# A change to a kernel

A Trainium2 kernel in raw Bass. Each change is traced through the code before it is run; then its result is given, and at the end why.

## The inputs

From the reference program:

~~~python
kernel_name = 'mk_dlrm_tower_d1_rec_r8_4e9ac8'
~~~

The reference program's inputs, by name, type and shape:

~~~text
dense_ctx: float32 [2048, 16]
ids: int32 [2048, 39]
tbl_0: float32 [1250, 16]
tbl_1: float32 [1250, 16]
tbl_2: float32 [12500, 16]
tbl_3: float32 [1250, 16]
tbl_4: float32 [125000, 16]
tbl_5: float32 [1000, 16]
tbl_6: float32 [1250, 16]
tbl_7: float32 [1250, 16]
tbl_8: float32 [125000, 16]
tbl_9: float32 [1250, 16]
tbl_10: float32 [1250, 16]
tbl_11: float32 [1250, 16]
tbl_12: float32 [1000, 16]
tbl_13: float32 [1250, 16]
tbl_14: float32 [1250, 16]
tbl_15: float32 [12500, 16]
tbl_16: float32 [1000, 16]
tbl_17: float32 [12500, 16]
tbl_18: float32 [1250, 16]
tbl_19: float32 [12500, 16]
tbl_20: float32 [1250, 16]
tbl_21: float32 [1250, 16]
tbl_22: float32 [12500, 16]
tbl_23: float32 [1250, 16]
tbl_24: float32 [12500, 16]
tbl_25: float32 [125000, 16]
tbl_26: float32 [12500, 16]
tbl_27: float32 [125000, 16]
tbl_28: float32 [125000, 16]
tbl_29: float32 [1000, 16]
tbl_30: float32 [12500, 16]
tbl_31: float32 [1250, 16]
tbl_32: float32 [1000, 16]
tbl_33: float32 [1250, 16]
tbl_34: float32 [125000, 16]
tbl_35: float32 [12500, 16]
tbl_36: float32 [1000, 16]
tbl_37: float32 [1250, 16]
tbl_38: float32 [1250, 16]
W_top1: float32 [272, 512]
b_top1: float32 [512]
W_top2: float32 [512, 256]
b_top2: float32 [256]
W_top3: float32 [256, 1]
L0_rec_w0: float32 [39, 39, 128]
L0_rec_w1: float32 [39, 64, 128]
L0_rec_w2: float32 [39, 64, 128]
L0_rec_b0: float32 [128]
L0_rec_b1: float32 [128]
L0_rec_b2: float32 [128]
~~~

## The kernel

This version passes the check below. Lines that stand in the diff are not repeated here, as marked.

~~~python
from contextlib import ExitStack
import concourse.bass as bass
import concourse.mybir as mybir
import numpy as np
B, F, D = 2048, 39, 16
S, H = 128, 64
N = B * D
CB = 32
CN = CB * D
CHUNKS = B // CB
GB = 128
GATHERS = B // GB
PER_GATHER = GB // CB
SHIFTS = (F + 1) // 2
JT = 3
T0 = -(-SHIFTS // JT)
LAST0 = (SHIFTS - JT * (T0 - 1)) * F
# ... lines 18 to 49 stand in the diff
        bt2 = [cols_sb[:, 7 + i:8 + i] for i in range(2)]
        wt3 = [cols_sb[:, 9 + i:10 + i] for i in range(2)]
        ids_sb = [sb(f"ids{i}", [GB, F], i32) for i in range(2)]
        rows_sb = [sb(f"rows{i}", [GB, F * D]) for i in range(2)]
# ... lines 54 to 82 stand in the diff
        last_summed = sem("last_summed")
        hidden1_done = sem("hidden1_done")
        hidden1_relu = sem("hidden1_relu")
        hidden2_done = sem("hidden2_done")
        hidden2_relu = sem("hidden2_relu")
# ... lines 88 to 113 stand in the diff
            def load_ids(t, p):
                sp.dma_start(ids_sb[p][:, :], ids[bass.ds(t * GB, GB), :]).then_inc(ids_loaded[p], 16)
            def store_rows(t, p, uses):
                sp.wait_ge(gathered[p], uses * F * 16)
                src = rows_sb[p][:, :].rearrange("b (f d) -> b f d", d=D)
                dst = x0_dram.rearrange("f (b d) -> b f d", d=D)[bass.ds(t * GB, GB), :, :]
                sp.dma_start(dst[:, 0:F, :], src).then_inc(stored[p], 16)
                sp.dma_start(dst[:, F:XROWS, :], src[:, 0:XROWS - F, :]).then_inc(stored[p], 16)
            def load_pairs(c):
                col = x0_dram[:, bass.ds(c * CN, CN)]
                for jj in range(JT):
                    n = (SHIFTS - jj + JT - 1) // JT
                    at = slice(jj * F, (jj + 1) * F)
                    sp.dma_start(xa[at, :], col[0:F, :]).then_inc(x0_loaded, 16)
                    step = col.ap[0][0]
                    shifted = bass.AP(tensor=col.tensor, offset=col.offset + jj * step,
                                      ap=[[step, F], [JT * step, n], [1, CN]])
                    sp.dma_start(xb[at, 0:n, :], shifted).then_inc(x0_loaded, 16)
            def load_fields(c, p):
                col = x0_dram[:, bass.ds(c * CN, CN)]
                step = col.ap[0][0]
                for hh in range(2):
                    n = (F + 1 - hh) // 2
# ... lines 137 to 249 stand in the diff
            for m in range(B // MB):
                dve.wait_ge(y_done, m + 1)
# ... lines 252 to 284 stand in the diff
                    k = n1 * m + j
                    if k >= 2:
                        pe.wait_ge(hidden1_relu, k - 1)
# ... lines 288 to 294 stand in the diff
                              stop=True).then_inc(hidden1_done, 1)
                pe.wait_ge(hidden1_relu, n1 * (m + 1))
# ... lines 297 to 303 stand in the diff
                if m:
                    pe.wait_ge(y_copied, m)
                for i in range(n2):
                    mm = pe.matmul(mlp[2][0:1, :], wt3[i], h2[:, i, :], start=i == 0, stop=i == n2 - 1)
                mm.then_inc(y_done, 1)
# ... lines 309 to 365 stand in the diff
        at = slice(j % JT * F, (j % JT + 1) * F)
        w0a[at, j // JT] = w0[first, second]
        if j:
            w0b[at, j // JT] = w0[second, first]
    def by_fields(w):
        tiles = np.zeros((2 * TK, H, w.shape[2]), w.dtype)
        tiles[:F] = w
        return np.ascontiguousarray(tiles.reshape(TK, 2 * H, w.shape[2]).transpose(1, 0, 2))
    def by_128(m):
        return np.ascontiguousarray(m.reshape(-1, 128, m.shape[1]).transpose(1, 0, 2))
    turned = np.r_[H:S, 0:H]
    wt1 = a["W_top1"]
    cols = np.concatenate(
        [a["L0_rec_b0"].reshape(1, S), a["L0_rec_b1"][turned].reshape(1, S),
         a["L0_rec_b2"].reshape(1, S), a["b_top1"].reshape(-1, 128), a["b_top2"].reshape(-1, 128),
         a["W_top3"].reshape(-1, 128)]).T
# ... lines 382 to 390 stand in the diff
        "cols": np.ascontiguousarray(cols),
    }
    names = list(arrays)
    for f in range(F):
        arrays[f"tbl_{f}"] = a[f"tbl_{f}"]
    nc = bacc.Bacc("TRN2", target_bir_lowering=False, num_devices=1)
    dram = {k: nc.dram_tensor(k, v.shape, mybir.dt.from_np(v.dtype), kind="ExternalInput").ap()
            for k, v in arrays.items()}
    out = nc.dram_tensor("out", (B, 1), mybir.dt.float32, kind="ExternalOutput").ap()
    tower(nc, [dram[f"tbl_{f}"] for f in range(F)], *[dram[k] for k in names], out)
    r = run_bass_kernel_spmd(nc, [arrays], core_ids=[0])
    return r.results[0]["out"]
~~~

## The check

Each version is built for the chip and then run in the instruction-level simulator with its race detector on. The run must end, and the outputs must be finite and agree with the reference within bounds. A version can fail by a data race, a semaphore race, a deadlock, NaN or inf, wrong values, a read of memory that it has not written, or a refusal by the build. The simulator fills memory that was never written with NaN and refuses most reads of bytes that still belong to an earlier tile. The race detector takes semaphore waits and drains, with what follows from them, as order. Queue order serves between TensorE's matmuls and transposes, except in the row-tile case below; on another engine it does not order a compute instruction's write after an earlier compute instruction's read, whatever the distance. It also counts as data races, when nothing orders them, two engines on one PSUM bank and 32-partition quadrant, reads included; two matmuls from different row tiles of one tiling mode into one bank and quadrant; and two Pool instructions in which different Q7 cores both read or both write the same 16 partitions, the cores being counted from each operand's start partition. A wait on an engine's compute instruction covers its earlier compute instructions. Most reads of SBUF or PSUM bytes last written under another tensor's name are refused, padding included.

## Change 1, to the kernel above

~~~diff
--- before.py
+++ after.py
@@ -18,32 +18,73 @@
 XROWS = F + SHIFTS - 1
 TK = -(-F // 2)
 PAIR = 2
-G0 = -(-T0 // PAIR)
-GK = TK // PAIR
-GC = G0 + 2 * GK
-SLOTS = 6
-assert GC % SLOTS == 0
+WHOLE, BY_POOL, BY_DVE = "whole", "low parts by GpSimd", "low parts by VectorE"
+KINDS = {
+    0: [BY_POOL, BY_DVE, BY_POOL, WHOLE],
+    1: [WHOLE, BY_POOL, BY_DVE, BY_POOL, WHOLE, BY_POOL, WHOLE, BY_DVE, BY_POOL, WHOLE],
+}
+KINDS[2] = KINDS[1]
+WHOLE_SLOTS, POOL_SLOTS, SPLIT_SLOTS = 3, 2, 3
 T1, T2 = 512, 256
 CTX = 16
 MB = 512
-def tower(nc, tables, ids, ctx_t, w0a, w0b, w1, w2, wt1, wt1c, wt2, cols, out):
-    f32, i32 = mybir.dt.float32, mybir.dt.int32
+STAGED = {0: 0, 1: T0, 2: T0 + TK}
+TURNED = T0 + 2 * TK
+ALL_TILES = TURNED + T0
+class Group:
+    def __init__(self, stage, chunk, g, counts):
+        total = T0 if stage == 0 else TK
+        self.stage, self.chunk, self.g, self.kind = stage, chunk, g, KINDS[stage][g]
+        self.tiles = range(PAIR * g, min(PAIR * (g + 1), total))
+        self.ends_layer = self.tiles[-1] == total - 1
+        self.rows = 128 if stage else (LAST0 if self.ends_layer else JT * F)
+        self.split = self.kind != WHOLE
+        self.n = counts["all"]
+        self.k = counts["split"]
+        self.of_kind = counts[self.kind]
+        counts["all"] += 1
+        counts["split"] += self.split
+        counts[self.kind] += 1
+        self.slot = self.of_kind % {WHOLE: WHOLE_SLOTS, BY_POOL: POOL_SLOTS, BY_DVE: 1}[self.kind]
+        self.split_slot = self.k % SPLIT_SLOTS
+def plan():
+    counts = dict.fromkeys(("all", "split", WHOLE, BY_POOL, BY_DVE), 0)
+    order = [(0, 0)]
+    for c in range(CHUNKS):
+        order += [(1, c)] + [(0, c + 1)] * (c + 1 < CHUNKS) + [(2, c)]
+    return {(stage, c): [Group(stage, c, g, counts) for g in range(len(KINDS[stage]))]
+            for stage, c in order}
+PLAN = plan()
+EVERY = [g for gs in PLAN.values() for g in gs]
+SPLITS = [g for g in EVERY if g.split]
+WHOLES = [g for g in EVERY if not g.split]
+LIKE = 2
+PER = {"all": sum(map(len, KINDS.values())),
+       "split": sum(k != WHOLE for ks in KINDS.values() for k in ks),
+       BY_POOL: sum(k == BY_POOL for ks in KINDS.values() for k in ks),
+       BY_DVE: sum(k == BY_DVE for ks in KINDS.values() for k in ks)}
+assert (PER["all"] - PER["split"]) % WHOLE_SLOTS == 0
+assert PER[BY_POOL] % POOL_SLOTS == 0 and PER["split"] % SPLIT_SLOTS == 0
+WHOLE_TILE, SPLIT_TILE = {}, {}
+for _stage in range(3):
+    for _group in PLAN[_stage, 0]:
+        for _t in _group.tiles:
+            _to = SPLIT_TILE if _group.split else WHOLE_TILE
+            _to[_stage, _t] = len(_to)
+def tower(nc, tables, ids, ctx_t, staged, wt1, wt1c, wt2, cols, out):
+    f32, f32r, i32 = mybir.dt.float32, mybir.dt.float32r, mybir.dt.int32
     ALU, ACT, AX = mybir.AluOpType, mybir.ActivationFunctionType, mybir.AxisListType
     x0_dram = nc.dram_tensor("x0_rows", (XROWS, N), f32, kind="Internal").ap()
     with ExitStack() as stack:
         def sb(name, shape, dt=f32):
             return stack.enter_context(nc.sbuf_tensor(name, shape, dt))
-        def bank(name, width=512):
-            return stack.enter_context(nc.psum_tensor(name, [128, width], f32))
+        def bank(name, banks=1):
+            return stack.enter_context(nc.psum_tensor(name, [128, banks * 512], f32))
         def sem(name):
             return stack.enter_context(nc.semaphore(name))
-        w0_sb = sb("w0_sb", [JT * F, T0, S])
-        w0b_sb = sb("w0b_sb", [JT * F, T0, S])
-        w1_sb = sb("w1_sb", [128, TK, S])
-        w2_sb = sb("w2_sb", [128, TK, S])
-        wt1_sb = sb("wt1_sb", [128, 2, T1])
-        wt1c_sb = sb("wt1c_sb", [CTX, T1])
-        wt2_sb = sb("wt2_sb", [128, T1 // 128, T2])
+        w_whole = sb("w_whole", [128, len(WHOLE_TILE), S])
+        w_high = sb("w_high", [128, len(SPLIT_TILE), S], f32r)
+        w_low = sb("w_low", [128, len(SPLIT_TILE), S], f32r)
         cols_sb = sb("cols_sb", [128, 3 + T1 // 128 + 2 * (T2 // 128)])
         bias = [cols_sb[:, i:i + 1] for i in range(3)]
         bt1 = [cols_sb[:, 3 + i:4 + i] for i in range(4)]
@@ -54,29 +95,48 @@
         xh = [sb(f"xh{i}", [128, TK, CN]) for i in range(2)]
         xa = sb("xa", [JT * F, CN])
         xb = sb("xb", [JT * F, T0, CN])
-        prod = sb("prod", [128, SLOTS, PAIR, CN])
+        prod_whole = sb("prod_whole", [128, WHOLE_SLOTS, PAIR, CN])
+        prod_pool = sb("prod_pool", [128, POOL_SLOTS, PAIR, CN])
+        high = sb("high", [128, SPLIT_SLOTS, PAIR, CN], f32r)
+        low = sb("low", [128, SPLIT_SLOTS, PAIR, CN], f32r)
         direct = sb("direct", [128, CN])
         last = sb("last", [128, CN])
         feats = sb("feats", [128, 2, B])
-        ctx_sb = sb("ctx_sb", [CTX, B])
-        ring = prod[:, :, :, :].rearrange("p s i n -> p (s i) n")
-        h1 = ring[:, 0:T1 // 128, :]
-        h2 = ring[:, 4:4 + T2 // 128, :]
-        y_sb = ring[0:1, 6:6 + B // MB, :]
+        stage_sb = xh[1][:, :, :].rearrange("p t n -> p (t n)")[:, 0:ALL_TILES * S].rearrange(
+            "p (t s) -> p t s", s=S)
+        flat = xh[0][:, :, :].rearrange("p t n -> p (t n)")
+        n1, n2 = T1 // 128, T2 // 128
+        wt1_sb = flat[:, 0:2 * T1].rearrange("p (i n) -> p i n", n=T1)
+        wt2_sb = flat[:, 1024:1024 + n1 * T2].rearrange("p (i n) -> p i n", n=T2)
+        wt1c_sb = flat[0:CTX, 2048:2048 + T1]
+        ctx_sb = flat[0:CTX, 2560:2560 + B]
+        h1 = xh[1][:, 0:n1, :]
+        h2 = xh[1][:, n1:n1 + n2, :]
+        y_sb = xh[1][0:1, 8:8 + B // MB, :]
         z = [bank(f"z{i}") for i in range(3)]
         xk = [bank("x1"), bank("x2")]
-        mlp = [bank(f"mlp{i}") for i in range(3)]
-        weights_loaded = sem("weights_loaded")
-        w0_loaded = sem("w0_loaded")
+        xa_ps = bank("xa_ps")
+        prod_dve = bank("prod_dve", PAIR)
+        prod_dve_v = prod_dve[:, :].rearrange("p (i n) -> p i n", n=CN)
+        mlp = [prod_dve[:, 0:512], prod_dve[:, 512:1024], xa_ps[:, :]]
+        staged_loaded = sem("staged_loaded")
+        cols_loaded = sem("cols_loaded")
+        mlp_loaded = sem("mlp_loaded")
         w0_summed = sem("w0_summed")
+        w_rounded = sem("w_rounded")
+        w_ready = sem("w_ready")
         pads_cleared = sem("pads_cleared")
         ids_loaded = [sem(f"ids_loaded{i}") for i in range(2)]
+        gather_begun = sem("gather_begun")
         gathered = [sem(f"gathered{i}") for i in range(2)]
-        gather_begun = sem("gather_begun")
         stored = [sem(f"stored{i}") for i in range(2)]
         xh_loaded = [sem(f"xh_loaded{i}") for i in range(2)]
         x0_loaded = sem("x0_loaded")
+        xa_copied = sem("xa_copied")
         products_ready = sem("products_ready")
+        high_ready = sem("high_ready")
+        low_by_pool = sem("low_by_pool")
+        low_by_dve = sem("low_by_dve")
         products_used = sem("products_used")
         relu_done = [sem(f"relu{i}_done") for i in range(3)]
         direct_summed = sem("direct_summed")
@@ -88,26 +148,26 @@
         y_done = sem("y_done")
         y_copied = sem("y_copied")
         y_stored = sem("y_stored")
-        def first_group(stage, c):
-            if stage == 0:
-                return 0 if isinstance(c, int) and c == 0 else GC * (c - 1) + G0 + GK
-            return GC * c + G0 + (0 if stage == 1 else GK + G0)
-        def groups_before(stage, c):
-            g = first_group(stage, c)
-            return g - G0 if stage == 2 and isinstance(c, int) and c == CHUNKS - 1 else g
-        def tiles_of(stage):
-            total = T0 if stage == 0 else TK
-            return [range(t, min(t + PAIR, total)) for t in range(0, total, PAIR)]
-        def slot(stage, c, g):
-            return (groups_before(stage, c if isinstance(c, int) else 1) + g) % SLOTS
+        def groups(stage, c):
+            return PLAN[stage, c if isinstance(c, int) else LIKE + (stage == 0)]
+        def count(c, group, value, per):
+            if isinstance(c, int):
+                return value
+            return (c - group.chunk) * PER[per] + value
+        def wait_count(engine, semaphore, c, group, value, per):
+            if value > 0:
+                engine.wait_ge(semaphore, count(c, group, value, per))
+        def wait_made(engine, stage, c):
+            group = groups(stage, c)[-1]
+            wait_count(engine, products_ready, c, group, group.n + 1, "all")
         def over_chunks(engine, step):
-            step(0)
-            step(1)
+            step(0, 0)
+            step(1, 1)
             with engine.Fori(1, CHUNKS // 2 - 1) as i:
                 step(2 * i, 0)
                 step(2 * i + 1, 1)
-            step(CHUNKS - 2)
-            step(CHUNKS - 1)
+            step(CHUNKS - 2, 0)
+            step(CHUNKS - 1, 1)
         block = stack.enter_context(nc.Block())
         @block.sync
         def _(sp):
@@ -137,113 +197,170 @@
                     spread = bass.AP(tensor=col.tensor, offset=col.offset + hh * step,
                                      ap=[[0, H], [2 * step, n], [1, CN]])
                     sp.dma_start(xh[p][hh * H:(hh + 1) * H, 0:n, :], spread).then_inc(xh_loaded[p], 16)
+            def block_of_chunks(t, p, uses, first=False, next_ids=True, next_rows=True):
+                sp.wait_ge(stored[p], uses * 32)
+                for q in range(PER_GATHER):
+                    c = PER_GATHER * t + q
+                    if not (first and q == 0):
+                        wait_made(sp, 0, c - 1)
+                    load_pairs(c)
+                    if not (first and q < 2):
+                        wait_made(sp, 2, c - 2)
+                    elif q == 1:
+                        sp.wait_ge(pads_cleared, 2)
+                    load_fields(c, q % 2)
+                    if q == 0 and next_ids:
+                        sp.wait_ge(gathered[p], uses * F * 16)
+                        load_ids(t + 2, p)
+                if next_rows:
+                    store_rows(t + 1, 1 - p, uses if p == 0 else uses + 1)
             load_ids(0, 0)
             load_ids(1, 1)
-            for dst, src in ((w0_sb, w0a), (w0b_sb, w0b)):
-                sp.dma_start(dst[:, :, :], src).then_inc(w0_loaded, 16)
-            for dst, src in ((w1_sb, w1), (w2_sb, w2), (wt1_sb, wt1), (wt2_sb, wt2)):
-                sp.dma_start(dst[:, :, :], src).then_inc(weights_loaded, 16)
-            for dst, src in ((wt1c_sb, wt1c), (cols_sb, cols), (ctx_sb, ctx_t)):
-                sp.dma_start(dst[:, :], src).then_inc(weights_loaded, 16)
-            def block_of_chunks(t, p, uses, peeled=None):
-                final = peeled == "last"
-                if not final:
-                    store_rows(t + 1, 1 - p, uses if p == 0 else uses + 1)
-                if peeled != "last" and peeled != "second_last":
-                    sp.wait_ge(gathered[p], uses * F * 16)
-                    load_ids(t + 2, p)
-                for q in range(PER_GATHER):
-                    c = PER_GATHER * t + q
-                    sp.wait_ge(stored[p], uses * 32)
-                    if not (peeled == "first" and q == 0):
-                        sp.wait_ge(products_ready, first_group(0, c) - GC + G0
-                                   if not isinstance(c, int) or c > 1 else G0)
-                    load_pairs(c)
-                    if not (peeled == "first" and q < 2):
-                        sp.wait_ge(products_ready, first_group(1, c - 1))
-                    load_fields(c, q % 2)
-            sp.wait_ge(pads_cleared, 2)
+            sp.dma_start(stage_sb, staged).then_inc(staged_loaded, 16)
+            sp.dma_start(cols_sb[:, :], cols).then_inc(cols_loaded, 16)
             store_rows(0, 0, 1)
-            block_of_chunks(0, 0, 1, "first")
+            block_of_chunks(0, 0, 1, first=True)
             block_of_chunks(1, 1, 1)
             with sp.Fori(1, GATHERS // 2 - 1) as i:
                 block_of_chunks(2 * i, 0, i + 1)
                 block_of_chunks(2 * i + 1, 1, i + 1)
-            block_of_chunks(GATHERS - 2, 0, GATHERS // 2, "second_last")
-            block_of_chunks(GATHERS - 1, 1, GATHERS // 2, "last")
+            block_of_chunks(GATHERS - 2, 0, GATHERS // 2, next_ids=False)
+            block_of_chunks(GATHERS - 1, 1, GATHERS // 2, next_ids=False, next_rows=False)
+            wait_made(sp, 2, CHUNKS - 2)
+            for dst, src in ((wt1_sb, wt1), (wt2_sb, wt2), (wt1c_sb, wt1c), (ctx_sb, ctx_t)):
+                sp.dma_start(dst, src).then_inc(mlp_loaded, 16)
             sp.wait_ge(y_copied, B // MB)
             sp.dma_start(out.rearrange("(m b) o -> o m b", b=MB), y_sb).then_inc(y_stored, 16)
             sp.wait_ge(y_stored, 16)
         @block.gpsimd
         def _(pool):
-            for p in range(2):
-                pool.memset(xh[p][H:128, TK - 1, :], 0.0).then_inc(pads_cleared, 1)
-            def gather(p, uses, first=False):
+            def begin_gather(p, uses, first=False):
                 pool.wait_ge(ids_loaded[p], uses * 16)
                 if not first:
                     pool.wait_ge(stored[p], (uses - 1) * 32)
                 pool.sem_inc(gather_begun, 1)
-                for f in range(F):
-                    pool.indirect_dma_start(
-                        rows_sb[p][:, f * D:(f + 1) * D], None, tables[f],
-                        bass.IndirectOffsetOnAxis(ap=ids_sb[p][:, f:f + 1], axis=0),
-                    ).then_inc(gathered[p], 16)
-            gather(0, 1, True)
-            gather(1, 1, True)
-            with pool.Fori(1, GATHERS // 2) as i:
-                gather(0, i + 1)
-                gather(1, i + 1)
+            def gather(p, f):
+                pool.indirect_dma_start(
+                    rows_sb[p][:, f * D:(f + 1) * D], None, tables[f],
+                    bass.IndirectOffsetOnAxis(ap=ids_sb[p][:, f:f + 1], axis=0),
+                ).then_inc(gathered[p], 16)
+            def chunk(c, p=None, fields=()):
+                fields = list(fields)
+                stages = [(1, c), (0, c + 1), (2, c)]
+                if isinstance(c, int) and c == CHUNKS - 1:
+                    stages.pop(1)
+                mine = [(g, at) for s, at in stages for g in groups(s, at) if g.kind == BY_POOL]
+                for i, (g, at) in enumerate(mine):
+                    low_parts(g, at)
+                    share = -(-len(fields) // (len(mine) - i))
+                    for _ in range(share):
+                        gather(p, fields.pop(0))
+            def low_parts(g, c):
+                wait_count(pool, high_ready, c, g, g.k + 1, "split")
+                n = len(g.tiles)
+                pool.tensor_tensor(
+                    low[0:g.rows, g.split_slot, 0:n, :], prod_pool[0:g.rows, g.slot, 0:n, :],
+                    high[0:g.rows, g.split_slot, 0:n, :].bitcast(f32), ALU.subtract,
+                ).then_inc(low_by_pool, 1)
+            pool.memset(xh[0][H:128, TK - 1, :], 0.0).then_inc(pads_cleared, 1)
+            begin_gather(0, 1, True)
+            for f in range(F):
+                gather(0, f)
+            pool.wait_ge(w_ready, 1)
+            pool.memset(xh[1][H:128, TK - 1, :], 0.0).then_inc(pads_cleared, 1)
+            begin_gather(1, 1, True)
+            for g in groups(0, 0):
+                if g.kind == BY_POOL:
+                    low_parts(g, 0)
+            half = (F + 1) // 2
+            chunk(0, 1, range(half))
+            chunk(1, 1, range(half, F))
+            quarters = [range(F * q // PER_GATHER, F * (q + 1) // PER_GATHER) for q in range(PER_GATHER)]
+            with pool.Fori(0, GATHERS // 2 - 1) as i:
+                for p in range(2):
+                    begin_gather(p, i + 2)
+                    for q in range(PER_GATHER):
+                        chunk(i * (2 * PER_GATHER) + (2 + PER_GATHER * p + q), p, quarters[q])
+            for c in range(2 + PER_GATHER * (GATHERS - 2), CHUNKS):
+                chunk(c)
         @block.vector
         def _(dve):
-            def products(stage, c, in0, in1):
-                for g, tiles in enumerate(tiles_of(stage)):
-                    before = groups_before(stage, c) + g
-                    if not isinstance(before, int) or before >= SLOTS:
-                        dve.wait_ge(products_used, before - SLOTS + 1)
-                    n = len(tiles)
-                    rows = 128 if stage else (LAST0 if tiles[0] == T0 - 1 else JT * F)
-                    t = slice(tiles[0], tiles[0] + n)
+            def low_parts(g, c):
+                wait_count(dve, high_ready, c, g, g.k + 1, "split")
+                n = len(g.tiles)
+                dve.tensor_tensor(
+                    low[0:g.rows, g.split_slot, 0:n, :], prod_dve_v[0:g.rows, 0:n, :],
+                    high[0:g.rows, g.split_slot, 0:n, :].bitcast(f32), ALU.subtract,
+                ).then_inc(low_by_dve, 1)
+            def products(stage, c, spread, shared, after=None):
+                owed = None
+                for g in groups(stage, c):
+                    if g.kind == WHOLE:
+                        into = prod_whole[:, g.slot, :, :]
+                        if g.of_kind >= WHOLE_SLOTS:
+                            wait_count(dve, products_used, c, g,
+                                       WHOLES[g.of_kind - WHOLE_SLOTS].n + 1, "all")
+                    elif g.kind == BY_POOL:
+                        into = prod_pool[:, g.slot, :, :]
+                        wait_count(dve, low_by_pool, c, g, g.of_kind - POOL_SLOTS + 1, BY_POOL)
+                    else:
+                        into = prod_dve_v
+                        wait_count(dve, low_by_dve, c, g, g.of_kind, BY_DVE)
+                    n = len(g.tiles)
+                    t = slice(g.tiles[0], g.tiles[0] + n)
                     dve.tensor_tensor(
-                        prod[0:rows, slot(stage, c, g), 0:n, :], in0[0:rows, t, :],
-                        in1[0:rows, :].unsqueeze(1).broadcast_to([rows, n, CN]), ALU.mult,
+                        into[0:g.rows, 0:n, :], spread[0:g.rows, t, :],
+                        shared[0:g.rows, :].unsqueeze(1).broadcast_to([g.rows, n, CN]), ALU.mult,
                     ).then_inc(products_ready, 1)
-                    yield g
+                    if owed:
+                        low_parts(owed, c)
+                    owed = g if g.kind == BY_DVE else None
+                    if g.g == 2 and after:
+                        after()
+                assert not owed
+            def sum_over_d(into, src, done):
+                dve.tensor_reduce(into, src[:, :].rearrange("p (b d) -> p b d", d=D),
+                                  axis=AX.X, op=ALU.add).then_inc(done, 1)
             def sum_last(c):
                 dve.wait_ge(relu_done[2], c + 1)
-                dve.tensor_reduce(feats[:, 1, bass.ds(c * CB, CB)],
-                                  last[:, :].rearrange("p (b d) -> p b d", d=D),
-                                  axis=AX.X, op=ALU.add).then_inc(last_summed, 1)
+                sum_over_d(feats[:, 1, bass.ds(c * CB, CB)], last, last_summed)
             def sum_direct(c):
                 dve.wait_ge(relu_done[1], 3 * c + 3)
-                dve.tensor_reduce(feats[:, 0, bass.ds(c * CB, CB)],
-                                  direct[:, :].rearrange("p (b d) -> p b d", d=D),
-                                  axis=AX.X, op=ALU.add).then_inc(direct_summed, 1)
+                sum_over_d(feats[:, 0, bass.ds(c * CB, CB)], direct, direct_summed)
             def layer0(c):
                 dve.wait_ge(x0_loaded, (c + 1) * 2 * JT * 16)
-                for _ in products(0, c, xb, xa):
-                    pass
-            def chunk(c, p=None):
-                p = c % 2 if p is None else p
-                known = isinstance(c, int)
-                uses = c // 2 + 1 if known else None
-                if known:
-                    dve.wait_ge(xh_loaded[p], 32 * uses)
-                else:
-                    dve.wait_ge(xh_loaded[p], 16 * c + (32 if p == 0 else 16))
+                dve.wait_ge(xa_copied, c + 1)
+                products(0, c, xb, xa_ps)
+            def chunk(c, p):
+                dve.wait_ge(xh_loaded[p], 16 * (c - p) + 32)
                 dve.wait_ge(relu_done[0], 3 * c + 2)
-                for g in products(1, c, xh[p], xk[0]):
-                    if g == 2 and not (known and c == 0):
-                        sum_last(c - 1)
-                if not (known and c == CHUNKS - 1):
+                begun = isinstance(c, int) and c == 0
+                products(1, c, xh[p], xk[0], None if begun else lambda: sum_last(c - 1))
+                if not (isinstance(c, int) and c == CHUNKS - 1):
                     layer0(c + 1)
                 dve.wait_ge(relu_done[1], 3 * c + 2)
-                for g in products(2, c, xh[p], xk[1]):
-                    if g == 2:
-                        sum_direct(c)
-            dve.wait_ge(w0_loaded, 32)
-            dve.tensor_tensor(w0_sb[:, :, :], w0_sb[:, :, :], w0b_sb[:, :, :],
-                              ALU.add).then_inc(w0_summed, 1)
-            dve.wait_ge(pads_cleared, 2)
+                products(2, c, xh[p], xk[1], lambda: sum_direct(c))
+            dve.wait_ge(staged_loaded, 16)
+            dve.tensor_tensor(stage_sb[:, 0:T0, :], stage_sb[:, 0:T0, :],
+                              stage_sb[:, TURNED:TURNED + T0, :], ALU.add).then_inc(w0_summed, 1)
+            dve.wait_ge(w0_summed, 1)
+            firsts = [g for stage in range(3) for g in PLAN[stage, 0]]
+            def weight_tiles(g):
+                n = len(g.tiles)
+                to = (SPLIT_TILE if g.split else WHOLE_TILE)[g.stage, g.tiles[0]]
+                at = STAGED[g.stage] + g.tiles[0]
+                return slice(to, to + n), stage_sb[:, at:at + n, :]
+            for g in firsts:
+                to, src = weight_tiles(g)
+                dve.tensor_copy((w_high if g.split else w_whole)[:, to, :], src).then_inc(w_rounded, 1)
+            dve.wait_ge(w_rounded, len(firsts))
+            for g in firsts:
+                if g.split:
+                    to, src = weight_tiles(g)
+                    last_low = dve.tensor_tensor(w_low[:, to, :], src, w_high[:, to, :].bitcast(f32),
+                                                 ALU.subtract)
+            last_low.then_inc(w_ready, 1)
+            dve.wait_ge(pads_cleared, 1)
             layer0(0)
             over_chunks(dve, chunk)
             sum_last(CHUNKS - 1)
@@ -252,33 +369,47 @@
                 dve.tensor_copy(y_sb[:, m, :], mlp[2][0:1, :]).then_inc(y_copied, 1)
         @block.tensor
         def _(pe):
-            def contract(stage, c, weights):
-                known = isinstance(c, int)
-                if not (known and c == 0):
+            def contract(stage, c):
+                if not (isinstance(c, int) and c == 0):
                     pe.wait_ge(relu_done[stage], (1 if stage == 2 else 3) * c)
-                total = T0 if stage == 0 else TK
-                for g, tiles in enumerate(tiles_of(stage)):
-                    pe.wait_ge(products_ready, groups_before(stage, c) + g + 1)
-                    for i, t in enumerate(tiles):
-                        rows = 128 if stage else (LAST0 if t == T0 - 1 else JT * F)
-                        mm = pe.matmul(z[stage][:, :], weights[0:rows, t, :],
-                                       prod[0:rows, slot(stage, c, g), i, :],
-                                       start=t == 0, stop=t == total - 1)
-                        if i == len(tiles) - 1:
-                            mm.then_inc(products_used, 1)
-            def chunk(c, p=None):
-                contract(1, c, w1_sb)
+                for g in groups(stage, c):
+                    def mm(weights, table, src, i, is_last=False):
+                        t = g.tiles[i]
+                        return pe.matmul(
+                            z[stage][:, :], weights[0:g.rows, table[stage, t], :],
+                            src[0:g.rows, i, :], start=t == 0 and weights is not w_low and src is not lows,
+                            stop=g.ends_layer and is_last)
+                    every = range(len(g.tiles))
+                    lows = None
+                    if g.kind == WHOLE:
+                        wait_count(pe, products_ready, c, g, g.n + 1, "all")
+                        src = prod_whole[:, g.slot, :, :]
+                        for i in every:
+                            done = mm(w_whole, WHOLE_TILE, src, i, i == every[-1])
+                    else:
+                        wait_count(pe, high_ready, c, g, g.k + 1, "split")
+                        highs = high[:, g.split_slot, :, :]
+                        lows = low[:, g.split_slot, :, :]
+                        for i in every:
+                            mm(w_high, SPLIT_TILE, highs, i)
+                            mm(w_low, SPLIT_TILE, highs, i)
+                        made = low_by_pool if g.kind == BY_POOL else low_by_dve
+                        wait_count(pe, made, c, g, g.of_kind + 1, g.kind)
+                        for i in every:
+                            done = mm(w_high, SPLIT_TILE, lows, i, i == every[-1])
+                    done.then_inc(products_used, 1)
+            def chunk(c, p):
+                contract(1, c)
                 if not (isinstance(c, int) and c == CHUNKS - 1):
-                    contract(0, c + 1, w0_sb)
-                contract(2, c, w2_sb)
-            pe.wait_ge(w0_summed, 1)
-            contract(0, 0, w0_sb)
-            pe.wait_ge(weights_loaded, 7 * 16)
+                    contract(0, c + 1)
+                contract(2, c)
+            pe.wait_ge(w_ready, 1)
+            contract(0, 0)
             over_chunks(pe, chunk)
+            pe.wait_ge(mlp_loaded, 64)
+            pe.wait_ge(cols_loaded, 16)
             pe.wait_ge(direct_summed, CHUNKS)
             pe.wait_ge(last_summed, CHUNKS)
-            n1 = T1 // 128
-            n2 = T2 // 128
             for m in range(B // MB):
                 at = slice(m * MB, (m + 1) * MB)
                 for j in range(n1):
@@ -288,7 +419,7 @@
                     if m and j < 2:
                         pe.wait_ge(hidden2_relu, n2 * m - 1 + j)
                     js = slice(j * 128, (j + 1) * 128)
-                    acc = mlp[k % 2][:, :]
+                    acc = mlp[k % 2]
                     pe.matmul(acc, wt1_sb[:, 0, js], feats[:, 0, at], start=True, stop=False)
                     pe.matmul(acc, wt1_sb[:, 1, js], feats[:, 1, at], start=False, stop=False)
                     pe.matmul(acc, wt1c_sb[:, js], ctx_sb[:, at], start=False,
@@ -297,7 +428,7 @@
                 for j in range(n2):
                     js = slice(j * 128, (j + 1) * 128)
                     for i in range(n1):
-                        mm = pe.matmul(mlp[j][:, :], wt2_sb[:, i, js], h1[:, i, :],
+                        mm = pe.matmul(mlp[j], wt2_sb[:, i, js], h1[:, i, :],
                                        start=i == 0, stop=i == n1 - 1)
                     mm.then_inc(hidden2_done, 1)
                 pe.wait_ge(hidden2_relu, n2 * (m + 1))
@@ -309,57 +440,85 @@
         @block.scalar
         def _(act):
             def layer_out(stage, c):
-                known = isinstance(c, int)
-                ends = groups_before(stage, c) + (G0 if stage == 0 else GK)
-                act.wait_ge(products_used, ends)
+                end = groups(stage, c)[-1]
+                wait_count(act, products_used, c, end, end.n + 1, "all")
+                begun = isinstance(c, int) and c == 0
                 if stage == 2:
-                    if not (known and c == 0):
+                    if not begun:
                         act.wait_ge(last_summed, c)
                     act.activation(last[:, :], z[2][:, :], ACT.Relu,
                                    bias=bias[2]).then_inc(relu_done[2], 1)
                     return
-                if not (known and c == 0):
-                    act.wait_ge(products_ready, groups_before(stage + 1, c) - GC + GK)
+                if not begun:
+                    wait_made(act, stage + 1, c - 1)
                 feed = slice(0, H) if stage == 0 else slice(H, 128)
                 leave = slice(H, 128) if stage == 0 else slice(0, H)
                 for half in (slice(0, H), slice(H, 128)):
                     act.activation(xk[stage][half, :], z[stage][feed, :], ACT.Relu,
                                    bias=bias[stage][feed, :]).then_inc(relu_done[stage], 1)
-                if stage == 0 and not (known and c == 0):
+                if stage == 0 and not begun:
                     act.wait_ge(direct_summed, c)
                 act.activation(direct[leave, :], z[stage][leave, :], ACT.Relu,
                                bias=bias[stage][leave, :]).then_inc(relu_done[stage], 1)
-            def chunk(c, p=None):
+            def copy_xa(c):
+                act.wait_ge(x0_loaded, (c + 1) * 2 * JT * 16)
+                if not (isinstance(c, int) and c == 0):
+                    wait_made(act, 0, c - 1)
+                act.activation(xa_ps[0:JT * F, :], xa[:, :], ACT.Copy).then_inc(xa_copied, 1)
+            def round_group(g, c):
+                wait_count(act, products_ready, c, g, g.n + 1, "all")
+                if g.k >= SPLIT_SLOTS:
+                    wait_count(act, products_used, c, g, SPLITS[g.k - SPLIT_SLOTS].n + 1, "all")
+                n = len(g.tiles)
+                src = prod_pool[:, g.slot, :, :] if g.kind == BY_POOL else prod_dve_v
+                act.activation(high[0:g.rows, g.split_slot, 0:n, :], src[0:g.rows, 0:n, :],
+                               ACT.Copy).then_inc(high_ready, 1)
+            def round_stage(stage, c, between=()):
+                between = dict(between)
+                for i, g in enumerate(g for g in groups(stage, c) if g.split):
+                    round_group(g, c)
+                    if i in between:
+                        between[i]()
+            def chunk(c, p):
+                final = isinstance(c, int) and c == CHUNKS - 1
+                begun = isinstance(c, int) and c == 0
+                during1 = {}
+                if not begun:
+                    during1[1] = lambda: layer_out(2, c - 1)
+                if not final:
+                    during1[2] = lambda: copy_xa(c + 1)
+                round_stage(1, c, during1)
+                if not final:
+                    round_stage(0, c + 1)
                 layer_out(1, c)
-                if not (isinstance(c, int) and c == CHUNKS - 1):
-                    layer_out(0, c + 1)
-                layer_out(2, c)
-            act.wait_ge(weights_loaded, 7 * 16)
+                round_stage(2, c, {} if final else {1: lambda: layer_out(0, c + 1)})
+            act.wait_ge(cols_loaded, 16)
+            copy_xa(0)
+            round_stage(0, 0)
             layer_out(0, 0)
             over_chunks(act, chunk)
-            n1 = T1 // 128
-            n2 = T2 // 128
+            layer_out(2, CHUNKS - 1)
             for m in range(B // MB):
                 for j in range(n1):
                     k = n1 * m + j
                     act.wait_ge(hidden1_done, k + 1)
                     if m and j == 0:
                         act.wait_ge(hidden2_done, n2 * m)
-                    act.activation(h1[:, j, :], mlp[k % 2][:, :], ACT.Relu,
+                    act.activation(h1[:, j, :], mlp[k % 2], ACT.Relu,
                                    bias=bt1[j]).then_inc(hidden1_relu, 1)
                 for j in range(n2):
                     act.wait_ge(hidden2_done, n2 * m + j + 1)
                     if m and j == 0:
                         act.wait_ge(y_done, m)
-                    act.activation(h2[:, j, :], mlp[j][:, :], ACT.Relu,
+                    act.activation(h2[:, j, :], mlp[j], ACT.Relu,
                                    bias=bt2[j]).then_inc(hidden2_relu, 1)
 def kernel(**inputs):
     import concourse.bacc as bacc
     from concourse.bass_utils import run_bass_kernel_spmd
     a = {k: np.ascontiguousarray(np.asarray(v)) for k, v in inputs.items()}
     w0 = a["L0_rec_w0"]
-    w0a = np.zeros((JT * F, T0, S), w0.dtype)
-    w0b = np.zeros((JT * F, T0, S), w0.dtype)
+    w0a = np.zeros((128, T0, S), w0.dtype)
+    w0b = np.zeros((128, T0, S), w0.dtype)
     first = np.arange(F)
     for j in range(SHIFTS):
         second = (first + j) % F
@@ -382,9 +541,8 @@
     arrays = {
         "ids": a["ids"],
         "ctx_t": np.ascontiguousarray(a["dense_ctx"].T),
-        "w0a": w0a, "w0b": w0b,
-        "w1": by_fields(a["L0_rec_w1"][:, :, turned]),
-        "w2": by_fields(a["L0_rec_w2"]),
+        "staged": np.concatenate([w0a, by_fields(a["L0_rec_w1"][:, :, turned]),
+                                  by_fields(a["L0_rec_w2"]), w0b], axis=1),
         "wt1": by_128(np.concatenate([wt1[H:2 * H], wt1[0:H], wt1[2 * H:4 * H]])),
         "wt1c": np.ascontiguousarray(wt1[4 * H:]),
         "wt2": by_128(a["W_top2"]),
~~~

### Trace

1. Hunks in order.
- Constants: `Group` and `PLAN` replace `SLOTS`. Groups are WHOLE, BY_POOL or BY_DVE, with 3, 2 and 1 slots, and 3 split slots. New weight buffers `w_whole`, `w_high`, `w_low`, the last two f32r.
- Buffers: `prod_whole`, `prod_pool`, `high`, `low`. `stage_sb`, `h1`, `h2`, `y_sb` are views of `xh[1]`; the MLP weights but for `wt3` are views of `xh[0]`. PSUM gains `xa_ps` and the two-bank `prod_dve`, which `mlp` aliases. New semaphores.
- Helpers: `groups`, `count`, `wait_count`, `wait_made`.
- SP: `store_rows` moves to the block end, one staged load, MLP loads at the end.
- Pool: gathers interleaved with `low_parts`.
- DVE: products by kind, weight split.
- PE: three matmuls per split tile.
- ACT: `copy_xa`, `round_group`.
- Host: the `staged` array.

2. Counts. SHIFTS=20, T0=7, TK=20, LAST0=78, ALL_TILES=54. Per chunk: all 24, POOL 2+4+4=10, DVE 1+2+2=5, split 15, whole 9. The asserts hold: 9%3, 10%2, 15%3 are 0.
- (0,0) has n 0-3, (1,c) n 4+24c.., (0,c+1) n 14+24c.., (2,c) n 18+24c...
- Symbolic c uses chunk 2 (3 for stage 0), and `(c - group.chunk) * PER` extrapolates exactly.
- `wait_made(act, stage + 1, c - 1)` for layer_out(0,c+1) waits for (1,c) products, for layer_out(1,c) for (2,c-1). These are the readers of `xk`.
- Every stage 1/2 list ends in WHOLE, so `assert not owed` holds. Stage 0's last group has one tile with 78 rows.

3. Space. PSUM: 3+2+1+2 = 8 banks, exactly full. SBUF bytes per partition:
- Whole tiles 1+8+8=17 give 8704. Split tiles 6+12+12=30, twice, give 30720.
- `xh` 81920, `xa` 2048, `xb` 14336.
- `prod_whole` 12288, `prod_pool` 8192, `high` and `low` 24576.
- `direct` and `last` 4096, `feats` 16384, `rows` 4992, `ids` 312, `cols` 44.
- The sum is 208612. The Trainium skill, "SBUF — State Buffer", gives about 208 KiB usable. About 4,200 bytes remain. `stage_sb` needs 6912 of 10240 columns, `ctx_sb` ends at 4608.

4. The staging alias. SP's first `load_fields` into `xh[1]` (t=0, q=1) waits `pads_cleared` 2. The second increment comes after `pool.wait_ge(w_ready, 1)`, so the DVE's staging reads are finished. Waiting for 2 needs both memsets. The DVE's wait for 1 can only be met by the first memset if the second is later: the second needs `w_ready`, so it may be issued before the DVE reaches that wait. Both come from one engine in order, and a value of 1 covers the first. Is the `xh[1]` pad ordered before the DVE reads it? It is, through `xh_loaded[1]`, whose DMA followed SP's wait for 2.

5. Gathers. Does gather 1 finish in time? Pool spreads it over chunks 0 and 1. SP needs it only at the end of block 0, after loading chunk 3, which waits for (0,2) and (2,1) products. Those need `low_by_pool`, which Pool gives without waiting on any later step of SP.
- Trip i, parity p starts gather t=2i+2+p at chunk 4t-6. It waits `ids_loaded[p]` and `stored[p]` for gather t-2.
- The store of t-2 is issued at the end of block t-3, after the load of chunk 4t-9. The ids of t load at block t-2, q=0, after `wait_made(sp, 0, 4t-9)`. Both precede chunk 4t-6.
- Gather t ends in chunk 4t-3 and is stored at the end of block t-1. That follows the load of chunk 4t-1, which waits (2,4t-3) products. These need chunk 4t-3 low parts, which do not depend on any later step of SP. There is no cycle.
- The last gather, t=15, covers chunks 54-57, and the tail runs 58-63. `gathered[p]` is waited at multiples of 624. The next gather on p starts only after `stored[p]`, which follows SP's wait.

6. `x0_loaded` and `xa`. ACT and DVE wait for 96(c+1). `load_pairs(c+1)` waits (0,c) products. The DVE made those after `xa_copied` c+1, so both waits and the ACT read of `xa` precede the next DMAs. `copy_xa(c)` overwrites `xa_ps` after (0,c-1) products, and the DVE reads it after `xa_copied`. The bank has one engine at a time.

7. `prod_dve`. DVE writes, ACT reads after `products_ready`, DVE reads after `high_ready`, and the next write waits `low_by_dve` of_kind. The product reads one PSUM input (`xa_ps` or `xk`) and writes PSUM fp32. `low_parts` reads one PSUM input. Pool's operands `prod_pool`, `high` and `low` are all SBUF, starting at partition 0.

8. `high`/`low` reuse. ACT's write of slot k%3 waits `products_used` for split k-3. PE incremented that after waiting on that group's low semaphore, so the low maker's read is covered. The write to `low` follows `high_ready` k+1, which follows that same wait. `prod_pool` reuse waits `low_by_pool` of_kind-1, and Pool's read followed ACT's. Consecutive Pool instructions use rows 0:128, 0:117 from partition 0, so each core keeps its own partitions. The pad memset on 64:128 is counted from its own start. Its neighbours are gathers on other buffers, and `low` lies elsewhere.

9. ACT order against deadlock, for chunk c.
- Stage 1 splits are g1,g2,g3,g5,g7,g8. After g2, layer_out(2,c-1) needs PE's (2,c-1), whose rounds are done, and `last_summed` c-1. The DVE after g2 waits `relu_done[2]` c in `sum_last`, and g2's product precedes it. The owed low for g2 comes after g3, and PE needs it only later.
- `copy_xa(c+1)` needs the load after (0,c), already made.
- layer_out(1,c) follows the stage 0 rounds. The third of these waits PE on split k-3, (1,c) g8, which needs nothing further.
- In stage 2, after g2's round, layer_out(0,c+1) needs PE's (0,c+1) and `direct_summed` c+1. The DVE gives that right after g2's product, waiting `relu_done[1]` 3c+3, already issued. There is no cycle.

10. Accumulation. Stage 0 starts split: `mm(w_high, highs, 0)` has start true, `w_low` false, and the `lows` matmuls false. Stages 1/2 start WHOLE with `lows` None. One start per layer. High·high + low·high + high·low drops only low·low. The Trainium skill does not say how ACT or DVE write f32r; every f32r matmul operand here is written under an f32r tensor.

11. MLP. The loads into `xh[0]` wait (2,62) products, its last reader. `h1` in `xh[1]` is written after `hidden1_done`, which follows PE's wait for `last_summed` 64, after all DVE products. That wait also orders the PE writes to the `prod_dve` and `xa_ps` banks, and ACT's reads precede through `relu_done[2]`. `y_sb` in tiles 8-11 is disjoint from `h1` and `h2`. All aliases keep one tensor name.

12. Weighing. No ordering fault follows from the printed lines. The riskiest new access is the load into `xh[1]` over the staged weights, closed by `sp.wait_ge(pads_cleared, 2)`. The remaining doubt is the f32r handling in the build and the small SBUF margin. A pass is forecast.

Verdict before the run: it passes the check (chance of passing: 66 in 100).

### Result

The version failed with a data race.

~~~text
RaceCondition: Serialization hazard (Pool instruction with Q7 core 0 writing SBUF partitions 64-79 then Pool instruction with Q7 core 4 writing SBUF partitions 64-79): the earlier instruction is Pool instruction #45 and engine Pool is only synchronized with Pool instructions through #5 when the current instruction issues; two Q7 cores both reading, or both writing, the same 16 SBUF partitions at the same time can corrupt data and hang the Pool engine (seen on trn2 hardware). Make the Pool engine wait for the earlier instruction's completion before it issues the current one.
Earlier instruction:
I-692 :  PL Memset wait:S[w_ready]>=1 out=[dt.float32@xh1_set+665088:[[10240, 64], [1, 512]]] mode=Const constant=0  update:S[pads_cleared]++1
Current instruction:
I-696 :  PL TensorTensor wait:S[high_ready]>=1 out=[dt.float32r@low_set:[[3072, 117], [1, 1024]]] in=[dt.float32@prod_pool_set:[[2048, 117], [1, 1024]], dt.float32@high_set:[[3072, 117], [1, 1024]]] op=AluOpType.subtract  update:S[low_by_pool]++1
~~~

## Trying a fix

The earlier instruction, I-692, is the second pad memset, on `xh[1][H:128, TK - 1, :]`. It starts at partition 64, so its core 0 writes 64-79. The current one, I-696, is the first `low_parts`; `low` starts at partition 0 with 117 rows, so its core 4 writes 64-79. The buffers differ, but the partitions are shared, which step 8 passes over. Pool's `high_ready` wait follows the DVE's `pads_cleared` wait for 1, which counts only the first memset. The change moved `low_parts` onto Pool behind a memset held back by `w_ready`, with no wait between. A repair has to make Pool wait for both memsets before its first subtraction. One wait before the prologue loop does so and leaves the gathers ahead of it alone. Later subtractions all start at partition 0, and both memsets at 64.

~~~diff
--- before.py
+++ after.py
@@ -270,4 +270,5 @@
             pool.memset(xh[1][H:128, TK - 1, :], 0.0).then_inc(pads_cleared, 1)
             begin_gather(1, 1, True)
+            pool.wait_ge(pads_cleared, 2)
             for g in groups(0, 0):
                 if g.kind == BY_POOL:
~~~

Pool now waits for 2 on `pads_cleared`, which only its own two memsets raise, both issued earlier, so every `low_parts` follows their completion. No later increment exists, so the wait adds neither a semaphore race nor a cycle: the second memset needs only `w_ready`, which the DVE gives without Pool. Space and counts are unchanged. What remains is a second fault later in the run, in the loops, the f32r sums or the MLP aliases; a pass is likelier. Chance of passing: 80 in 100.

The patched version passed the check.

The run confirms that a wait on Pool for both memsets closes the fault; the patched version was not run on a chip. It cures the fault and gives up only the overlap of the second memset with the first subtraction. The same wait could stand directly after that memset. "The change moved `low_parts` onto Pool" is inexact: the change adds them. "With no wait between" is false: waits on `ids_loaded[1]` and `high_ready` stand there, but neither covers the second memset. "A repair has to make Pool wait for both memsets" is too strong: the first was already covered through `high_ready`, so only the second lacked a wait.

## Why change 1 failed

The rule that decides the case comes from the check and the message: Q7 cores are counted from each operand's start partition, and two Pool instructions in which different cores both read, or both write, the same 16 partitions need between them a wait that covers the earlier one or an explicit drain, whatever the tensor. The message reports corruption and hangs on trn2. The Trainium skill, "GPSIMD Engine Reference", agrees that consecutive Pool instructions are no barrier between cores. Before the change only gathers followed the memsets on Pool.

The trace in hindsight. Step 8 reached the place and closed it wrongly: "The pad memset on 64:128 is counted from its own start. Its neighbours are gathers on other buffers, and `low` lies elsewhere." The first sentence is true. Of the second, the half about gathers is false for the later memset, and the half about `low` is true but beside the point. Only the first memset has gathers as its next instructions. After the `xh[1]` memset the code runs `begin_gather(1, 1, True)`, which issues no gather, and then `low_parts(g, 0)`.

Mapping the cores of both instructions and following `high_ready` 1 back to `pads_cleared` 1 would have shown the gap. Step 4 followed SP's wait for `pads_cleared` 2 and the DVE's wait for 1, but never asked whether Pool itself waits for its second memset. Step 12 inherited the error.

The counts of steps 2 and 5 and the sum of 208612 bytes in step 3 recount correctly, except that step 5's blocks and chunks for the store of t-2 and the ids of t hold only from t=3 on, and that the formula 18+24c for (2,c) in step 2 does not hold for the last chunk: with no (0,64), (2,63) starts at 14+24·63. `PLAN` gives that chunk its own numbers, so nothing rests on it.

To carry over. When a change puts a Pool compute instruction after a Pool instruction whose operand starts at another partition, map the Q7 cores from each operand's start, regardless of tensor. Where different cores both read, or both write, the same 16 partitions, find the wait or explicit drain on Pool that covers the earlier instruction's completion.
